# A change to a kernel

A Trainium2 kernel in raw Bass. Each change is traced through the code before it is run; then its result is given, and at the end why.

## The inputs

From the reference program:

~~~python
kernel_name = 'mk_gnn_ffn_d2_gnn_r32_7d6529'
~~~

The reference program's inputs, by name, type and shape:

~~~text
x: float32 [512, 512]
src: int32 [16384]
dst: int32 [16384]
edge_attr_16: float32 [16384, 16]
edge_weight: float32 [16384]
L0_gnn_Wq: float32 [512, 512]
L0_gnn_bq: float32 [512]
L0_gnn_Wk: float32 [512, 512]
L0_gnn_bk: float32 [512]
L0_gnn_Wv: float32 [512, 512]
L0_gnn_bv: float32 [512]
L0_gnn_Wo: float32 [512, 512]
L0_gnn_bo: float32 [512]
L0_gnn_We: float32 [16, 8]
L0_gnn_be: float32 [8]
L0_ffn_router_w: float32 [512, 8]
L0_ffn_router_b: float32 [8]
L0_ffn_gate_up_proj: float32 [8, 512, 2048]
L0_ffn_gate_up_proj_bias: float32 [8, 2048]
L0_ffn_down_proj: float32 [8, 1024, 512]
L0_ffn_down_proj_bias: float32 [8, 512]
L1_gnn_ln_gamma: float32 [512]
L1_gnn_ln_beta: float32 [512]
L1_gnn_cheb_W: float32 [5, 512, 512]
L1_gnn_cheb_b: float32 [512]
L1_gnn_lin_W: float32 [512, 512]
L1_gnn_lin_b: float32 [512]
L1_ffn_Wr: float32 [8, 512]
L1_ffn_br: float32 [8]
L1_ffn_W1: float32 [8, 512, 1024]
L1_ffn_b1: float32 [8, 1024]
L1_ffn_W2: float32 [8, 1024, 512]
L1_ffn_b2: float32 [8, 512]
~~~

## The kernel

This version passes the check below. Parts that the changes do not touch are left out, as marked.

~~~python
from contextlib import ExitStack
import concourse.bass as bass
from concourse import mybir
from concourse.alu_op_type import AluOpType as ALU
ACT = mybir.ActivationFunctionType
F32 = mybir.dt.float32
F16 = mybir.dt.float16
I32 = mybir.dt.int32
U32 = mybir.dt.uint32
AX_X = mybir.AxisListType.X
P = 128
X_SCALE = 16.0
W_SCALE = 256.0
XW_BACK = 1.0 / (X_SCALE * W_SCALE)
# ... lines 15 to 22 left out
        self.eng, self.sem, self.base, self.k = eng, sem, 0, 0
    def add(self, ins):
        self.k += 1
        ins.then_inc(self.sem, 1)
    def link(self, ins):
        self.k += 1
        ins.then_inc(self.sem, 1)
        self.eng.wait_ge(self.sem, self.base + self.k)
def build_network(nc, a, out):
    N, D = a["x"].shape
    T = N // P
    K = D // P
# ... lines 35 to 40 left out
    NE = a["router_b"].shape[0]
    J = a["chunks0"].shape[1]
    W = 64
    S = 160
    TAIL = S - P
    MORE = 2 * N // (S + 1)
    PASSES = NE + MORE
# ... lines 48 to 50 left out
    with ctx:
        def sb(name, shape, dt):
            return ctx.enter_context(nc.sbuf_tensor(name, shape, dt))
        def sem(name):
            return ctx.enter_context(nc.semaphore(name))
        KB = 256
        r_stage = sb("r_stage", [P, 24 * KB], F32)
        r_split = sb("r_split", [P, 48 * KB], F32)
        r_gnn = sb("r_gnn", [P, 48 * KB], F32)
        r_work = sb("r_work", [P, 28 * KB], F32)
        r_mid = sb("r_mid", [P, 16 * KB], F32)
# ... lines 62 to 64 left out
        diag = sb("diag", [P, T, P], F32)
        def view(region, start_kb, n, dt, pattern=None, **sizes):
            per = 2 if dt == F16 else 1
            ap = region[:, int(start_kb * KB):int(start_kb * KB) + n // per]
            if dt != F32:
                ap = ap.bitcast(dt)
            return ap.rearrange(pattern, **sizes) if pattern else ap
        xT_hi = view(r_xT, 0, K * N, F16, "p (k n) -> p k n", k=K)
        xT_lo = view(r_xT, 4, K * N, F16, "p (k n) -> p k n", k=K)
        adj = view(r_split, 40, T * N, F32, "p (t n) -> p t n", t=T)
        lap_hi = view(r_lap, 0, T * N, F16, "p (t n) -> p t n", t=T)
        lap_lo = view(r_lap, 4, T * N, F16, "p (t n) -> p t n", t=T)
# ... lines 77 to 115 left out
        prob = [view(r_work, 4 * b, H * P, F32, "p (h j k) -> p h j k", h=H, j=GP) for b in range(2)]
# ... lines 117 to 135 stand in the diff
        bk_lo = view(r_work, 4, T * D, F16, "p (t d) -> p t d", t=T)
        xT_f = [view(r_work, 2 * k, N, F32) for k in range(K)]
# ... lines 138 to 140 left out
        ones = sb("ones", [P, P], F32)
# ... lines 142 to 164 left out
        ndinv = sb("ndinv", [P, T], F32)
# ... lines 166 to 188 left out
        chosen = sb("chosen", [P, T, NE], F16)
        place = sb("place", [P, T, NE], F32)
        before_me = sb("before_me", [P, P], F16)
        ones_h = sb("ones_h", [P, P], F16)
# ... lines 193 to 203 left out
        xe = sb("xe", [P, 8], F32)
# ... lines 205 to 219 stand in the diff
        pb = [ctx.enter_context(nc.psum_tensor(f"pb{i}", [P, 512], F32)) for i in range(8)]
# ... lines 221 to 264 left out
        o_psum = sem("o_psum")
# ... lines 266 to 268 left out
        x1_ready = sem("x1_ready")
# ... lines 270 to 273 left out
        lapf_ready = sem("lapf_ready")
        laphi_ready = sem("laphi_ready")
        laplo_ready = sem("laplo_ready")
# ... lines 277 to 283 left out
        list_ready = sem("list_ready")
# ... lines 285 to 287 left out
        xnhi_ready = sem("xnhi_ready")
# ... lines 289 to 295 stand in the diff
        term_ready = sem("term_ready")
# ... lines 297 to 300 left out
        class Expert:
# ... lines 302 to 332 left out
            def hid_bank(self, part, b):
                return pb[b][:, OFF * part:OFF * part + S]
# ... lines 335 to 340 left out
            def hid_w(self, ap, part, k):
                o = part * K * P + k * P
                return ap[:, o:o + P]
# ... lines 344 to 348 left out
        ex = [Expert(f) for f in range(2)]
        AHEAD = 4
        LAG = 3
        block = ctx.enter_context(nc.Block())
        def bc(ap, pos, n):
            shape = list(ap.shape)
            u = ap.unsqueeze(pos)
            shape.insert(pos, n)
            return u.to_broadcast(shape)
        def slot_bank(s):
            return pb[7][0:P if s == 0 else TAIL, 416 + 4 * s:418 + 4 * s]
        def at_slot(p, s):
            n = P if s == 0 else TAIL
            return slots[0:n, bass.ds(p, 1), s, 1:2].rearrange("p e c -> p (e c)")
        def at_expert(ap, e, col):
# ... lines 364 to 384 stand in the diff
            for dst, name in ((src_i, "src"), (dst_i, "dst"), (w_f, "edge_weight")):
                sp.dma_start(dst, a[name].rearrange("(c p) -> c p", p=P)).then_inc(edges_in, 16)
            for m, name in enumerate(("Wq", "Wk", "Wv", "Wo")):
                sp.dma_start(w_raw[m].rearrange("p (k n) -> p k n", k=K),
                             a[name].rearrange("(k p) n -> p k n", p=P)).then_inc(wraw_in[m], 16)
                if m == 0:
                    sp.dma_start(attr, a["attr"]).then_inc(attr_in, 16)
# ... lines 392 to 394 left out
            def load_chunk(x, e, w, c):
                if not (isinstance(e, int) and e == 0 and c < 4):
                    sp.wait_ge(x.whi, e * J + (c - 3))
                    sp.wait_ge(x.wlo, e * J + (c - 3))
# ... lines 399 to 406 stand in the diff
                    sp.dma_start(rows[:, t, :], x_sb[:, t, :]).then_inc(x_kept[f], 16)
                for s, n in enumerate((P, TAIL)):
                    o = N + 1 + s * P
# ... lines 410 to 446 stand in the diff
            for t in range(T):
# ... lines 448 to 454 stand in the diff
            with sp.Fori(1, NE) as e:
# ... lines 456 to 458 left out
            sp.wait_ge(ex[1].y_free, last + 2)
            sp.dma_start(out, x_dram[1][1:N + 1, :]).then_inc(out_done, 16)
            sp.wait_ge(out_done, 16)
        @block.gpsimd
        def _(pool):
# ... lines 464 to 533 left out
            def send_all(f):
# ... lines 535 to 546 stand in the diff
            send_all(0)
# ... lines 548 to 552 left out
        def _(act):
# ... lines 554 to 576 left out
            def weight_hi(x, e, c):
                act.wait_ge(x.w_in[c % 4], e * 32 + (c // 4 + 1) * 16)
                if not (isinstance(e, int) and e == 0 and c < J):
                    act.wait_ge(x.down, e * J + (c - J + 1))
                nc.scalar.activation(x.hi(c), x.stage(c), ACT.Copy, scale=W_SCALE).then_inc(x.whi, 1)
            x_hi(0)
            for m in range(4):
                act.wait_ge(wraw_in[m], 16)
                nc.scalar.activation(qkvo_hi[m], w_raw[m].rearrange("p (k n) -> p k n", k=K), ACT.Copy,
                                     scale=W_SCALE).then_inc(qw_hi, 1)
# ... lines 587 to 599 left out
            def sources(i, b, free):
# ... lines 601 to 608 left out
                for c in range(AC):
                    act.wait_ge(off_ready, i * (2 * AC) + (b * AC + c + 1))
                    nc.scalar.activation(src_hot[b][:, c, :], src_off[:, c, :], ACT.Relu, bias=ones[:, 0:1],
                                         scale=-1.0).then_inc(hot_act, 1)
# ... lines 613 to 635 left out
            def head_out(t):
# ... lines 637 to 639 left out
                nc.scalar.activation(oT_hi[t % 2], pb[t % 2][:, :].rearrange("p (k n) -> p k n", k=K), ACT.Copy,
                                     scale=X_SCALE).then_inc(ohi_ready, 1)
# ... lines 642 to 646 left out
            x_hi(1)
# ... lines 648 to 660 stand in the diff
                    if not (first and j < 2):
                        act.wait_ge(x.act, s - 1)
                    nc.scalar.activation(gl_b[b], x.hid_bank(0, b), ACT.Gelu_apprx_sigmoid,
                                         bias=at_expert(bias[0], e, j), scale=XW_BACK).then_inc(x.gate, 1)
                else:
                    if not (first and j < 2):
# ... lines 667 to 687 stand in the diff
                    nc.scalar.activation(yT[:, d, :], out_bank(d), ACT.Identity,
                                         bias=at_expert(bias[x.f], p, x.out_col + d), scale=XW_BACK / SHARE)\
                        .then_inc(x.yt_act, 1)
            def weigh(x, p):
                act.wait_ge(x.y_psum, p + 1)
                act.wait_ge(x.slots_ready, p + 1)
# ... lines 694 to 728 stand in the diff
                                     scale=cols[:, 2, k:k + 1]).then_inc(xf_ready, 1)
                act.wait_ge(xf_ready, k + 1)
                nc.scalar.activation(xT_hi[:, k, :], xT_f[k], ACT.Copy).then_inc(xhi_ready, 1)
            act.wait_ge(ex[0].down, last * J + J)
            for c in range(AHEAD):
                weight_hi(ex[1], 0, c)
            for i in range(4):
                for t in range(T):
                    act.wait_ge(term_ready, T * i + t + 1)
                    if i >= 1:
# ... lines 739 to 744 stand in the diff
            nc.scalar.activation(logit[:, :, :], logit[:, :, :], ACT.Exp).then_inc(rt_exp, 1)
            experts(1)
        @block.vector
        def _(dve):
# ... lines 749 to 779 left out
            def weight_lo(x, e, c):
                dve.wait_ge(x.whi, e * J + (c + 1))
                V.scalar_tensor_tensor(x.lo(c), x.stage(c), W_SCALE, x.hi(c), ALU.mult, ALU.subtract)\
                    .then_inc(x.wlo, 1)
# ... lines 784 to 967 left out
            def choose(f):
# ... lines 969 to 987 left out
                V.tensor_scalar(chosen[:, :, :], comb[:, :, :], 0.0, None, ALU.not_equal).then_inc(comb_ready, 1)
                dve.wait_ge(comb_ready, f + 1)
            def split_shares(a, b):
                ch.link(V.tensor_scalar(share[:, :, 0, a:b], combp[:, :, a:b], SHARE, None, ALU.mult))
                ch.link(V.scalar_tensor_tensor(share[:, :, 1, a:b], combp[:, :, a:b], SHARE, share[:, :, 0, a:b],
                                               ALU.mult, ALU.subtract))
# ... lines 994 to 1000 stand in the diff
                ch.link(V.tensor_copy(combp[:, :, 0:NE], comb[:, :, :]))
# ... lines 1002 to 1012 stand in the diff
                ch.link(V.tensor_scalar(code[:, :], first8[:, :], -1.0, float(3 * NE), ALU.mult, ALU.add))
                for m in range(3):
# ... lines 1015 to 1020 stand in the diff
                ch.add(V.tensor_reduce(list_f[:, 16:17], list_f[:, 0:8], AX_X, ALU.add))
# ... lines 1022 to 1037 stand in the diff
                dve.wait_ge(list_ready, f + 1)
            def to_slots(x, e):
                if not (isinstance(e, int) and e == 0):
                    dve.wait_ge(x.slots_psum, e)
                for t in range(T):
                    ins = V.tensor_scalar(to_slot[:, t, :], iota_n[:, 0:S], at_pass(placep, t, e), None,
                                          ALU.is_equal)
                ins.then_inc(x.slot_ready, 1)
# ... lines 1046 to 1055 stand in the diff
                dve.wait_ge(x.slots_psum, e + 1)
                V.tensor_copy(slots[:, bass.ds(e, 1), 0, :].rearrange("p e c -> p (e c)"), slot_bank(0))
                V.tensor_copy(slots[0:TAIL, bass.ds(e, 1), 1, :].rearrange("p e c -> p (e c)"), slot_bank(1))\
                    .then_inc(x.slots_ready, 1)
            def turn_in(x, p):
                dve.wait_ge(x.down, (p + 1) * J)
# ... lines 1062 to 1064 left out
            def weigh(x, p):
# ... lines 1066 to 1068 left out
                V.tensor_scalar(y_sb[0:TAIL, 1, :], pb[5][0:TAIL, :], at_slot(p, 1), None, ALU.mult)\
                    .then_inc(x.y_dve, 1)
            def logits(f):
                dve.wait_ge(rt_psum, f + 1)
                V.scalar_tensor_tensor(logit[:, :, :], pb[2][:, 0:T * NE].rearrange("p (t e) -> p t e", t=T), XW_BACK,
                                       bc(rt_b[f][:, :], 1, T), ALU.mult, ALU.add).then_inc(rt_logit, 1)
                dve.wait_ge(rt_logit, 1 if f == 0 else 3)
# ... lines 1076 to 1139 stand in the diff
                dve.wait_ge(xhi_ready, 2 * K + k + 1)
                V.tensor_tensor(xT_lo[:, k, :], xT_f[k], xT_hi[:, k, :], ALU.subtract).then_inc(xlo_ready, 1)
# ... lines 1142 to 1152 left out
            def term_lo(i, t):
                dve.wait_ge(bhi_ready, T * i + t + 1)
                V.scalar_tensor_tensor(bk_lo[:, t, :], bk[i % 2][:, t, :], B_SCALE if i < 3 else B_SCALE / 2,
                                       bk_hi[:, t, :], ALU.mult, ALU.subtract).then_inc(blo_ready, 1)
            for i in range(4):
                for t in range(T):
                    term(i, t)
# ... lines 1160 to 1165 stand in the diff
                if i == 2:
# ... lines 1167 to 1192 left out
        def _(pe):
            MM = nc.tensor.matmul
            def mm3(o, sh, sl, mh, ml, start, stop):
                MM(o, sh, mh, start=start, stop=False)
                MM(o, sh, ml, start=False, stop=False)
                return MM(o, sl, mh, start=False, stop=stop)
# ... lines 1199 to 1323 left out
            for t in range(T + 2):
                if t < T:
                    transpose_prob(t)
                if 1 <= t <= T:
# ... lines 1328 to 1336 stand in the diff
                for t in range(T):
# ... lines 1338 to 1341 left out
                last.then_inc(rt_psum, 1)
# ... lines 1343 to 1354 stand in the diff
                pe.wait_ge(x.aux_ready, e + 1)
                for s in range(2):
                    at = slice(P * s, min(P * s + P, S))
                    for t in range(T):
                        for part in range(2):
# ... lines 1360 to 1385 stand in the diff
                    pe.wait_ge(x.act, s - 1)
                if j == 0:
                    pe.wait_ge(x.xghi, 2 * e + 2)
                    pe.wait_ge(x.xglo, 2 * e + 2)
# ... lines 1390 to 1403 stand in the diff
                    wh, wl = x.out_w(x.hi(j), d), x.out_w(x.lo(j), d)
                    o = out_bank(d)
                    MM(o, wh, ah_b[j % 4], start=j == 0 and d % 2 == 0, stop=False, skip_group_check=True)
                    MM(o, wh, al_b[j % 4], start=False, stop=False, skip_group_check=True)
# ... lines 1408 to 1448 stand in the diff
            route(0)
# ... lines 1450 to 1457 stand in the diff
                        last = mm3(pb[bank + t][:, :], xT_hi[:, k, at], xT_lo[:, k, at], cheb_at(m, k, 0),
                                   cheb_at(m, k, 1), k == 0, stop and k == K - 1)
# ... lines 1460 to 1465 stand in the diff
                    at = slice(t * P, (t + 1) * P)
# ... lines 1467 to 1493 left out
def kernel(**inputs):
# ... lines 1495 to 1499 left out
    E, J, P = 8, 8, 128
    def into(w):
        return w.reshape(E, 4, P, J, P).transpose(0, 3, 2, 1, 4).reshape(E, J, P, 4 * P)
    gu, down = g["L0_ffn_gate_up_proj"], g["L0_ffn_down_proj"].reshape(E, J, P, 512)
# ... lines 1504 to 1530 left out
~~~

## The check

Each version is built for the chip and then run in the instruction-level simulator with its race detector on. The run must end, and the outputs must be finite and agree with the reference within bounds. A version can fail by a data race, a semaphore race, a deadlock, NaN or inf, wrong values, a read of memory that it has not written, or a refusal by the build. The simulator fills memory that was never written with NaN and refuses most reads of bytes that still belong to an earlier tile.

## Change 1, to the kernel above

~~~diff
--- before.py
+++ after.py
@@ -117,19 +117,25 @@
         probT = [view(r_work, 8 + 4 * b, H * P, F32, "p (h q) -> p h q", h=H) for b in range(2)]
         oT_hi = [view(r_work, 16 + 2 * b, K * P, F16, "p (k n) -> p k n", k=K) for b in range(2)]
         oT_lo = [view(r_work, 17 + 2 * b, K * P, F16, "p (k n) -> p k n", k=K) for b in range(2)]
-        lap_f = [view(r_work, 2 * t, N, F32) for t in range(T)]
+        lap_f = [view(r_gnn, 2 * t, N, F32) for t in range(T)]
         gl_b = [view(r_work, 0.625 * b, S, F32) for b in range(2)]
         ac_b = [view(r_work, 1.25 + 0.625 * b, S, F32) for b in range(2)]
         ah_b = [view(r_work, 2.5 + 0.3125 * b, S, F16) for b in range(4)]
         al_b = [view(r_work, 3.75 + 0.3125 * b, S, F16) for b in range(4)]
         yT = view(r_work, 5, K * S, F32, "p (k s) -> p k s", k=K)
-        xg_hi = view(r_work, 8, K * S, F16, "p (k s) -> p k s", k=K)
-        xg_lo = view(r_work, 9.25, K * S, F16, "p (k s) -> p k s", k=K)
+        xg_hi = [view(r_work, 8 + 8 * b, K * S, F16, "p (k s) -> p k s", k=K) for b in range(2)]
+        xg_lo = [view(r_work, 9.25 + 8 * b, K * S, F16, "p (k s) -> p k s", k=K) for b in range(2)]
         to_slot = view(r_work, 10.5, T * S, F16, "p (t s) -> p t s", t=T)
         y_sb = view(r_work, 12, 2 * D, F32, "p (s d) -> p s d", s=2)
         xn_hi = view(r_mid, 8, T * D, F16, "p (t d) -> p t d", t=T)
         xn_lo = view(r_mid, 12, T * D, F16, "p (t d) -> p t d", t=T)
-        cheb_raw = view(r_mid, 0, K * D, F32, "p (k n) -> p k n", k=K)
+        CHEB_ORDER = (4, 3, 2, 1, 0, 5)
+        cheb_raw = {4: view(r_gnn, 8, K * D, F32, "p (k n) -> p k n", k=K),
+                    3: view(r_gnn, 16, K * D, F32, "p (k n) -> p k n", k=K),
+                    1: view(r_gnn, 40, K * D, F32, "p (k n) -> p k n", k=K),
+                    2: view(r_split, 24, K * D, F32, "p (k n) -> p k n", k=K),
+                    0: view(r_split, 32, K * D, F32, "p (k n) -> p k n", k=K),
+                    5: view(r_split, 40, K * D, F32, "p (k n) -> p k n", k=K)}
         cheb_all = r_gnn[:, :].bitcast(F16)
         bk = [view(r_mid, 8 * b, T * D, F32, "p (t d) -> p t d", t=T) for b in range(2)]
         bk_hi = view(r_work, 0, T * D, F16, "p (t d) -> p t d", t=T)
@@ -205,15 +211,15 @@
         base8 = sb("base8", [P, 8], F32)
         is_xe = sb("is_xe", [P, MORE, NE], F32)
         xsel = sb("xsel", [P, T, MORE, NE], F32)
-        placep = sb("placep", [P, T, PASSES + 1], F32)
-        combp = sb("combp", [P, T, PASSES + 1], F32)
-        share = sb("share", [P, T, 2, PASSES + 1], F16)
+        placep = sb("placep", [P, T, PASSES + 2], F32)
+        combp = sb("combp", [P, T, PASSES + 2], F32)
+        share = sb("share", [P, T, 2, PASSES + 2], F16)
         aux = sb("aux", [P, T, 2, 2], F16)
-        slots = sb("slots", [P, PASSES + 1, 2, 2], F32)
+        slots = sb("slots", [P, PASSES + 2, 2, 2], F32)
         vacant = sb("vacant", [P, 2], F32)
         spare_i = sb("spare_i", [P, 2], I32)
         spare_row = sb("spare_row", [P, 2], F32)
-        rows_i = sb("rows_i", [P, PASSES + 1, 2], U32)
+        rows_i = sb("rows_i", [P, PASSES + 2, 2], U32)
         list_f = sb("list_f", [1, 24], F32)
         list_i = [sb(f"list_i{f}", [1, 24], I32) for f in range(2)]
         x_dram = [nc.dram_tensor(f"x_dram{f}", [N + 1 + S, D], F32, kind="Internal").ap() for f in range(2)]
@@ -289,7 +295,7 @@
         xnlo_ready = sem("xnlo_ready")
         late_in = sem("late_in")
         moe_tables = sem("moe_tables")
-        cheb_in = sem("cheb_in")
+        cheb_in = [sem(f"cheb_in{m}") for m in range(K + 2)]
         cheb_hi = sem("cheb_hi")
         cheb_lo = sem("cheb_lo")
         term_psum = sem("term_psum")
@@ -364,21 +370,19 @@
             return ap[:, bass.ds(e, 1), col:col + 1].rearrange("p e c -> p (e c)")
         def at_pass(ap, t, e):
             return ap[:, t:t + 1, bass.ds(e, 1)].rearrange("p t e -> p (t e)")
-        def further(f, eng, body):
+        def count_more(f, eng):
             eng.wait_ge(list_ready, f + 1)
-            some = eng.value_load(list_i[f][0:1, 0:1], min_val=0, max_val=1)
-            with eng.If(some):
-                with eng.Fori(NE, PASSES) as e:
-                    here = eng.value_load(list_i[f][0:1, bass.ds(e - NE, 1)], min_val=0, max_val=1)
-                    with eng.If(here):
-                        body(e)
-        def number_last(f, eng):
-            return eng.value_load(list_i[f][0:1, 16:17], min_val=0, max_val=MORE) + (NE - 1)
+            return eng.value_load(list_i[f][0:1, 16:17], min_val=0, max_val=MORE)
+        def further(eng, n, body):
+            with eng.If(n > 0):
+                with eng.Fori(0, MORE // 2) as i:
+                    with eng.If(n > i * 2):
+                        body(i * 2 + NE, 0)
+                    with eng.If(n > i * 2 + 1):
+                        body(i * 2 + (NE + 1), 1)
         def cheb_at(m, k, part):
             o = (m * 2 + part) * (K * D) + k * D
             return cheb_all[:, o:o + D]
-        def cheb_part(m, k, part):
-            return cheb_all[:, bass.ds(m * (2 * K * D) + (part * K * D + k * D), D)]
         @block.sync
         def _(sp):
             sp.dma_start(x_sb[:, :, :], a["x"].rearrange("(t p) d -> p t d", p=P)).then_inc(x_in, 16)
@@ -399,8 +403,7 @@
                 s = chunks[x.f].rearrange("e j p n -> p e j n")[:, bass.ds(w, 1), c:c + 1, :]
                 sp.dma_start(x.stage(c), s.rearrange("p e j n -> p (e j n)")).then_inc(x.w_in[c % 4], 16)
             def load_matrix(m):
-                s = a["cheb_lin"].rearrange("m (k p) n -> p m k n", p=P)[:, bass.ds(m, 1), :, :]
-                sp.dma_start(cheb_raw, s.rearrange("p m k n -> p (m k) n")).then_inc(cheb_in, 16)
+                sp.dma_start(cheb_raw[m], a["cheb_lin"][m].rearrange("(k p) n -> p k n", p=P)).then_inc(cheb_in[m], 16)
             def keep_x(f):
                 rows = x_dram[f][1:N + 1, :].rearrange("(t p) d -> p t d", p=P)
                 for t in range(T):
@@ -410,37 +413,30 @@
                     sp.dma_start(x_dram[f][o:o + n, :], x_sb[0:n, 0, :]).then_inc(x_kept[f], 16)
             def more_experts(f):
                 x = ex[f]
-                sp.wait_ge(list_ready, f + 1)
+                n = count_more(f, sp)
                 w = sp.value_load(list_i[f][0:1, 8:9], min_val=0, max_val=NE - 1)
                 for c in range(AHEAD):
                     load_chunk(x, NE, w, c)
-                def body(e):
+                def body(e, par):
                     w = sp.value_load(list_i[f][0:1, bass.ds(e - NE + 8, 1)], min_val=0, max_val=NE - 1)
                     for c in range(AHEAD, J):
                         load_chunk(x, e, w, c)
                     v = sp.value_load(list_i[f][0:1, bass.ds(e - NE + 9, 1)], min_val=0, max_val=NE - 1)
                     for c in range(AHEAD):
                         load_chunk(x, e + 1, v, c)
-                further(f, sp, body)
-                return number_last(f, sp)
+                further(sp, n, body)
+                return n + (NE - 1)
             for c in range(J):
                 load_chunk(ex[0], 0, 0, c)
             sp.wait_ge(x1_ready, T)
             keep_x(0)
             for c in range(J):
                 load_chunk(ex[0], 1, 1, c)
-                if c == 5:
-                    sp.wait_ge(o_psum, T)
-                    load_matrix(0)
-            with sp.Fori(2, NE - 1) as e:
-                for c in range(J):
-                    load_chunk(ex[0], e, e, c)
-                    if c == 5:
-                        sp.wait_ge(cheb_hi, (e - 1) * K)
-                        sp.wait_ge(cheb_lo, (e - 1) * K)
-                        load_matrix(e - 1)
-            for c in range(J):
-                load_chunk(ex[0], NE - 1, NE - 1, c)
+            for m, e0, e1 in ((4, 2, 4), (3, 4, 6), (1, 6, NE)):
+                load_matrix(m)
+                with sp.Fori(e0, e1) as e:
+                    for c in range(J):
+                        load_chunk(ex[0], e, e, c)
             last = more_experts(0)
             sp.wait_ge(ex[0].y_free, last + 2)
             rows = x_dram[0][1:N + 1, :].rearrange("(t p) d -> p t d", p=P)
@@ -448,7 +444,12 @@
                 sp.dma_start(x_sb[:, t, :], rows[:, t, :]).then_inc(x_back, 16)
             sp.wait_ge(ex[0].whi, last * J + (J + AHEAD))
             sp.wait_ge(ex[0].wlo, last * J + (J + AHEAD))
-            for c in range(J):
+            load_matrix(2)
+            for c in range(AHEAD):
+                load_chunk(ex[1], 0, 0, c)
+            load_matrix(0)
+            load_matrix(5)
+            for c in range(AHEAD, J):
                 load_chunk(ex[1], 0, 0, c)
             sp.wait_ge(xn_ready, 4 * T)
             keep_x(1)
@@ -535,12 +536,10 @@
                 nc.gpsimd.memset(settled[:, f, 0:1], 0.0).then_inc(ex[f].y_free, 1)
                 for e in range(NE):
                     send_back(f, e)
-                pool.wait_ge(list_ready, f + 1)
-                some = pool.value_load(list_i[f][0:1, 0:1], min_val=0, max_val=1)
-                with pool.If(some):
+                n = count_more(f, pool)
+                with pool.If(n > 0):
                     for i in range(MORE):
-                        here = pool.value_load(list_i[f][0:1, i:i + 1], min_val=0, max_val=1)
-                        with pool.If(here):
+                        with pool.If(n > i):
                             send_back(f, NE + i)
                         nc.gpsimd.memset(settled[:, f, 1 + PASSES + i:2 + PASSES + i], 0.0)
             inv_sqrt(1)
@@ -648,13 +647,15 @@
             node_hi(0)
             act.wait_ge(rt_logit, 2)
             nc.scalar.activation(tw[:, :, 1], rsum[:, :], ACT.Exp).then_inc(rt_exp, 1)
-            for t in range(T):
-                act.wait_ge(lapf_ready, t + 1)
-                nc.scalar.activation(lap_hi[:, t, :], lap_f[t], ACT.Copy).then_inc(laphi_ready, 1)
-            def expert_step(x, e, j, matrix=False):
+            def act_hi(x, s, j, early):
+                act.wait_ge(x.act, s + 1)
+                if not early:
+                    act.wait_ge(x.down, s - 3)
+                nc.scalar.activation(ah_b[j % 4], ac_b[j % 2], ACT.Copy,
+                                     scale=X_SCALE * XW_BACK if x.f == 0 else X_SCALE).then_inc(x.ahi, 1)
+            def expert_step(x, e, j, par, first=False):
                 b, s = j % 2, e * J + j
-                first = isinstance(e, int) and e == 0
-                if j == 0 and not first:
+                if j == 3 and not first:
                     turn_in(x, e - 1)
                 act.wait_ge(x.hid_psum, s + 1)
                 if x.f == 0:
@@ -667,21 +668,17 @@
                         act.wait_ge(x.alo, s - 1)
                     nc.scalar.activation(ac_b[b], x.hid_bank(0, b), ACT.Gelu, bias=at_expert(bias[1], e, j),
                                          scale=XW_BACK).then_inc(x.act, 1)
-                if j == 2 and not first:
+                if not (first and j == 0):
+                    act_hi(x, s - 1, (j - 1) % J, first and j < 5)
+                if first and x.f == 0 and j == 2:
+                    act.wait_ge(lapf_ready, T)
+                if first and x.f == 1 and j == 0:
+                    act.wait_ge(cheb_lo, (K + 2) * K)
+                weight_hi(x, e, j + AHEAD)
+                if j == 4:
+                    gathered_hi(x, e + 1, 1 - par)
+                if j == 6 and not first:
                     weigh(x, e - 1)
-                weight_hi(x, e, j + AHEAD)
-                if matrix and 2 <= j < 2 + K:
-                    if j == 2:
-                        act.wait_ge(cheb_in, e * 16)
-                    nc.scalar.activation(cheb_part(e - 1, j - 2, 0), cheb_raw[:, j - 2, :], ACT.Copy,
-                                         scale=W_SCALE).then_inc(cheb_hi, 1)
-                act.wait_ge(x.act, s + 1)
-                if not (first and j < 4):
-                    act.wait_ge(x.down, s - 3)
-                nc.scalar.activation(ah_b[j % 4], ac_b[b], ACT.Copy,
-                                     scale=X_SCALE * XW_BACK if x.f == 0 else X_SCALE).then_inc(x.ahi, 1)
-                if j == J - 1:
-                    gathered_hi(x, e + 1)
             def turn_in(x, p):
                 act.wait_ge(x.down, (p + 1) * J)
                 for d in range(2):
@@ -694,35 +691,53 @@
                 act.wait_ge(x.y_free, p + 1)
                 nc.scalar.activation(y_sb[:, 0, :], pb[4][:, :], ACT.Identity, scale=at_slot(p, 0))\
                     .then_inc(x.y_act, 1)
-            def gathered_hi(x, e):
+            def gathered_hi(x, e, par):
                 for i in range(2):
                     act.wait_ge(x.xg_psum, e * 4 + (i + 1))
-                    nc.scalar.activation(xg_hi[:, 2 * i:2 * i + 2, :],
+                    nc.scalar.activation(xg_hi[par][:, 2 * i:2 * i + 2, :],
                                          pb[4 + i][:, :].rearrange("p (k n) -> p k n", k=2)[:, :, 0:S],
                                          ACT.Copy).then_inc(x.xghi, 1)
             def experts(f):
                 x = ex[f]
-                gathered_hi(x, 0)
-                if f == 0:
-                    act.wait_ge(laplo_ready, T)
+                gathered_hi(x, 0, 0)
                 for j in range(J):
-                    expert_step(x, 0, j)
-                with act.Fori(1, NE - 1) as e:
+                    expert_step(x, 0, j, 0, True)
+                n = count_more(f, act)
+                with act.Fori(0, NE // 2 - 1) as i:
                     for j in range(J):
-                        expert_step(x, e, j, f == 0)
+                        expert_step(x, i * 2 + 1, j, 1)
+                    for j in range(J):
+                        expert_step(x, i * 2 + 2, j, 0)
                 for j in range(J):
-                    expert_step(x, NE - 1, j)
-                def body(e):
+                    expert_step(x, NE - 1, j, 1)
+                def body(e, par):
                     for j in range(J):
-                        expert_step(x, e, j)
-                further(f, act, body)
-                last = number_last(f, act)
+                        expert_step(x, e, j, par)
+                further(act, n, body)
+                last = n + (NE - 1)
+                act_hi(x, last * J + (J - 1), J - 1, False)
                 turn_in(x, last)
                 weigh(x, last)
                 return last
+            def cheb_part_hi(n):
+                m = CHEB_ORDER[n]
+                act.wait_ge(cheb_in[m], 16)
+                if m in (2, 1):
+                    act.wait_ge(cheb_lo, K * (4 - m))
+                elif m == 0:
+                    act.wait_ge(laplo_ready, T)
+                elif m == K + 1:
+                    act.wait_ge(cheb_lo, K * 4)
+                for k in range(K):
+                    nc.scalar.activation(cheb_at(m, k, 0), cheb_raw[m][:, k, :], ACT.Copy, scale=W_SCALE)\
+                        .then_inc(cheb_hi, 1)
             last = experts(0)
             act.dma_start(cb_bc[:, :], a["cheb_b"].partition_broadcast(P)).then_inc(late_in, 16)
             act.dma_start(lb_bc[:, :], a["lin_b"].partition_broadcast(P)).then_inc(late_in, 16)
+            for t in range(T):
+                nc.scalar.activation(lap_hi[:, t, :], lap_f[t], ACT.Copy).then_inc(laphi_ready, 1)
+            for n in range(2):
+                cheb_part_hi(n)
             for k in range(K):
                 act.wait_ge(xt_psum, 2 * K + k + 1)
                 nc.scalar.activation(xT_f[k], pb[4 + k][:, :], ACT.Identity, bias=cols[:, 3, k:k + 1],
@@ -739,6 +754,7 @@
                         act.wait_ge(term_psum, T * (i + 1))
                     nc.scalar.activation(bk_hi[:, t, :], bk[i % 2][:, t, :], ACT.Copy,
                                          scale=B_SCALE if i < 3 else B_SCALE / 2).then_inc(bhi_ready, 1)
+                cheb_part_hi(i + 2)
             x_hi(3)
             node_hi(1)
             act.wait_ge(rt_logit, 4)
@@ -994,7 +1010,7 @@
             def places(f):
                 dve.wait_ge(moe_tables, 5)
                 dve.wait_ge(place_psum, f + 1)
-                counts = pb[3][:, 0:T * NE].rearrange("p (t e) -> p t e", t=T)
+                counts = pb[2][:, 2 * T * NE:3 * T * NE].rearrange("p (t e) -> p t e", t=T)
                 ch.link(V.scalar_tensor_tensor(place[:, :, :], counts, 1.0, chosen[:, :, :], ALU.add, ALU.mult))
                 ch.link(V.tensor_scalar(placep[:, :, 0:NE], place[:, :, :], 1.0, None, ALU.subtract))
                 to_slots(ex[f], 0)
@@ -1002,11 +1018,11 @@
                 split_shares(0, NE)
                 to_aux(ex[f], 0)
             def find_more(f):
-                counts = pb[3][:, T * NE:(T + 1) * NE]
+                counts = pb[2][:, 3 * T * NE:(3 * T + 1) * NE]
                 for m in range(3):
                     ins = V.tensor_scalar(over[:, m, :], counts, float(S * (m + 1)), None, ALU.is_gt)
                     (ch.add if m < 2 else ch.link)(ins)
-            def list_more(f):
+            def list_codes(f):
                 ch.link(V.tensor_tensor(over[:, :, :], over[:, :, :], rank_c[:, :].rearrange("p (m e) -> p m e", m=3),
                                         ALU.mult))
                 ch.link(V.max(first8[:, :], over[:, :, :].rearrange("p m e -> p (m e)")))
@@ -1015,6 +1031,7 @@
                     ins = V.tensor_scalar(step8[:, :, m], code[:, :], NE * (m + 1) - 0.5, None, ALU.is_gt)
                     (ch.add if m < 2 else ch.link)(ins)
                 ch.link(V.tensor_reduce(depth[:, :], step8[:, :, :], AX_X, ALU.add))
+            def list_experts(f):
                 ch.add(V.tensor_scalar(base8[:, :], depth[:, :], float(S), float(S), ALU.mult, ALU.add))
                 ch.add(V.tensor_scalar(list_f[:, 0:8], first8[0:1, :], 1.0, None, ALU.min))
                 ch.link(V.scalar_tensor_tensor(xe[:, :], depth[:, :], -float(NE), code[:, :], ALU.mult, ALU.add))
@@ -1022,16 +1039,19 @@
                 ch.add(V.tensor_copy(list_f[:, 8:16], xe[0:1, :]))
                 ch.link(V.tensor_tensor(is_xe[:, :, :], bc(iota_e[:, 0:NE], 1, MORE), bc(xe[:, 0:MORE], 2, NE),
                                         ALU.is_equal))
-                ch.add(V.tensor_copy(list_i[f][:, 0:17], list_f[:, 0:17]))
+                ch.link(V.tensor_copy(list_i[f][:, 0:17], list_f[:, 0:17]))
+            def list_places(f):
                 ch.link(V.tensor_tensor(xsel[:, :, :, :], bc(placep[:, :, 0:NE], 2, MORE), bc(is_xe[:, :, :], 1, T),
                                         ALU.mult))
                 ch.link(V.tensor_reduce(placep[:, :, NE:PASSES], xsel[:, :, :, :], AX_X, ALU.add))
-                ch.add(V.tensor_tensor(placep[:, :, NE:PASSES], placep[:, :, NE:PASSES], bc(base8[:, 0:MORE], 1, T),
-                                       ALU.subtract))
+                ch.link(V.tensor_tensor(placep[:, :, NE:PASSES], placep[:, :, NE:PASSES], bc(base8[:, 0:MORE], 1, T),
+                                        ALU.subtract))
+            def list_shares(f):
                 ch.link(V.tensor_tensor(xsel[:, :, :, :], bc(comb[:, :, :], 2, MORE), bc(is_xe[:, :, :], 1, T),
                                         ALU.mult))
                 ch.link(V.tensor_reduce(combp[:, :, NE:PASSES], xsel[:, :, :, :], AX_X, ALU.add))
                 split_shares(NE, PASSES)
+            def list_biases(f):
                 ch.link(V.tensor_tensor(bias_sel[f], bc(bias[f][:, 0:NE, :].rearrange("p e c -> p c e"), 1, MORE),
                                         bc(is_xe[:, :, :], 2, cols_of[f]), ALU.mult))
                 V.tensor_reduce(bias[f][:, NE:PASSES, :], bias_sel[f], AX_X, ALU.add).then_inc(list_ready, 1)
@@ -1046,10 +1066,10 @@
             def to_aux(x, e):
                 V.tensor_copy(aux[:, :, :, 1], share[:, :, :, bass.ds(e, 1)].rearrange("p t s e -> p t (s e)"))\
                     .then_inc(x.aux_ready, 1)
-            def gathered_lo(x, e):
+            def gathered_lo(x, e, par):
                 for i in range(2):
                     dve.wait_ge(x.xg_psum, e * 4 + (i + 3))
-                    V.tensor_copy(xg_lo[:, 2 * i:2 * i + 2, :],
+                    V.tensor_copy(xg_lo[par][:, 2 * i:2 * i + 2, :],
                                   pb[6 + i][:, :].rearrange("p (k n) -> p k n", k=2)[:, :, 0:S])\
                         .then_inc(x.xglo, 1)
             def slots_of(x, e):
@@ -1076,64 +1096,85 @@
             logits(0)
             choose(0)
             places(0)
-            for t in range(T):
+            def laplacian(t):
                 dve.wait_ge(dinv_psum, T)
-                V.scalar_tensor_tensor(lap_f[t], adj[:, t, :], ndinv[:, t:t + 1], pb[1][:, :], ALU.mult, ALU.mult)\
+                V.scalar_tensor_tensor(lap_f[t], adj[:, t, :], ndinv[:, t:t + 1], pb[3][:, :], ALU.mult, ALU.mult)\
                     .then_inc(lapf_ready, 1)
             def laplacian_lo():
                 for t in range(T):
                     dve.wait_ge(laphi_ready, t + 1)
                     V.tensor_tensor(lap_lo[:, t, :], lap_f[t], lap_hi[:, t, :], ALU.subtract)\
                         .then_inc(laplo_ready, 1)
-            def expert_step(x, e, j, matrix=False):
+            def act_lo(x, s, j):
+                dve.wait_ge(x.ahi, s + 1)
+                V.scalar_tensor_tensor(al_b[j % 4], ac_b[j % 2], X_SCALE * XW_BACK if x.f == 0 else X_SCALE,
+                                       ah_b[j % 4], ALU.mult, ALU.subtract).then_inc(x.alo, 1)
+            def expert_step(x, e, j, par, first=False):
                 b, s = j % 2, e * J + j
-                first = isinstance(e, int) and e == 0
-                if j == 0 and not first:
+                if j == 3 and not first:
                     turn_in(x, e - 1)
-                if j == 5:
-                    to_slots(x, e + 1)
-                    to_aux(x, e + 1)
                 if x.f == 0:
+                    if not (first and j < 2):
+                        dve.wait_ge(x.alo, s - 1)
                     dve.wait_ge(x.gate, s + 1)
                     V.scalar_tensor_tensor(ac_b[b], x.hid_bank(1, b), at_expert(bias[0], e, J + j), gl_b[b], ALU.add,
                                            ALU.mult).then_inc(x.act, 1)
-                if j == 2 and not first:
+                if not (first and j == 0):
+                    act_lo(x, s - 1, (j - 1) % J)
+                weight_lo(x, e, j + AHEAD)
+                if j == 4:
+                    gathered_lo(x, e + 1, 1 - par)
+                    slots_of(x, e + 1)
+                if j == 5:
+                    to_slots(x, e + 2)
+                    to_aux(x, e + 2)
+                if j == 6 and not first:
                     weigh(x, e - 1)
-                weight_lo(x, e, j + AHEAD)
-                if matrix and 2 <= j < 2 + K:
-                    dve.wait_ge(cheb_hi, (e - 1) * K + (j - 1))
-                    V.scalar_tensor_tensor(cheb_part(e - 1, j - 2, 1), cheb_raw[:, j - 2, :], W_SCALE,
-                                           cheb_part(e - 1, j - 2, 0), ALU.mult, ALU.subtract).then_inc(cheb_lo, 1)
-                dve.wait_ge(x.ahi, s + 1)
-                V.scalar_tensor_tensor(al_b[j % 4], ac_b[b], X_SCALE * XW_BACK if x.f == 0 else X_SCALE, ah_b[j % 4],
-                                       ALU.mult, ALU.subtract).then_inc(x.alo, 1)
-                if j == J - 1:
-                    gathered_lo(x, e + 1)
-                    slots_of(x, e + 1)
             def experts(f):
                 x = ex[f]
-                gathered_lo(x, 0)
+                gathered_lo(x, 0, 0)
                 slots_of(x, 0)
+                to_slots(x, 1)
+                to_aux(x, 1)
                 find_more(f)
-                if f == 0:
-                    laplacian_lo()
                 for j in range(J):
-                    expert_step(x, 0, j)
-                    if j == 2:
-                        list_more(f)
-                with dve.Fori(1, NE - 1) as e:
+                    if f == 0 and j < 2:
+                        laplacian(2 * j)
+                        laplacian(2 * j + 1)
+                    expert_step(x, 0, j, 0, True)
+                    if 2 <= j < 7:
+                        (list_codes, list_experts, list_places, list_shares, list_biases)[j - 2](f)
+                n = count_more(f, dve)
+                with dve.Fori(0, NE // 2 - 1) as i:
                     for j in range(J):
-                        expert_step(x, e, j, f == 0)
+                        expert_step(x, i * 2 + 1, j, 1)
+                    for j in range(J):
+                        expert_step(x, i * 2 + 2, j, 0)
                 for j in range(J):
-                    expert_step(x, NE - 1, j)
-                def body(e):
+                    expert_step(x, NE - 1, j, 1)
+                def body(e, par):
                     for j in range(J):
-                        expert_step(x, e, j)
-                further(f, dve, body)
-                last = number_last(f, dve)
+                        expert_step(x, e, j, par)
+                further(dve, n, body)
+                last = n + (NE - 1)
+                act_lo(x, last * J + (J - 1), J - 1)
                 turn_in(x, last)
                 weigh(x, last)
+            def laplacian_lo():
+                for t in range(T):
+                    dve.wait_ge(laphi_ready, t + 1)
+                    V.tensor_tensor(lap_lo[:, t, :], lap_f[t], lap_hi[:, t, :], ALU.subtract)\
+                        .then_inc(laplo_ready, 1)
+            def cheb_part_lo(n):
+                m = CHEB_ORDER[n]
+                for k in range(K):
+                    dve.wait_ge(cheb_hi, n * K + k + 1)
+                    V.scalar_tensor_tensor(cheb_at(m, k, 1), cheb_raw[m][:, k, :], W_SCALE, cheb_at(m, k, 0), ALU.mult,
+                                           ALU.subtract).then_inc(cheb_lo, 1)
             experts(0)
+            laplacian_lo()
+            for n in range(2):
+                cheb_part_lo(n)
             dve.wait_ge(x_back, 16 * T)
             layernorm(2, xn, again=True)
             for k in range(K):
@@ -1160,6 +1201,7 @@
                     if t >= 1:
                         term_lo(i, t - 1)
                 term_lo(i, T - 1)
+                cheb_part_lo(i + 2)
                 if i == 0:
                     dve.wait_ge(late_in, 32)
                     ch.link(V.tensor_tensor(x_sb[:, :, :], x_sb[:, :, :], bc(lb_bc[:, :], 1, T), ALU.add))
@@ -1328,9 +1370,10 @@
                     attend(t - 1)
                 if t >= 2:
                     project(t - 2)
+            pe.wait_ge(x1_ready, T)
             for t in range(T):
                 pe.wait_ge(diag_ready, t + 1)
-                MM(pb[1][:, t * P:(t + 1) * P], ones[:, :], diag[:, t, :], start=True, stop=True)\
+                MM(pb[3][:, t * P:(t + 1) * P], ones[:, :], diag[:, t, :], start=True, stop=True)\
                     .then_inc(dinv_psum, 1)
             def route(f):
                 pe.wait_ge(rt_split_lo, 2)
@@ -1343,12 +1386,12 @@
             def positions(f):
                 pe.wait_ge(comb_ready, f + 1)
                 for t in range(T):
-                    o = pb[3][:, t * NE:(t + 1) * NE]
+                    o = pb[2][:, (2 * T + t) * NE:(2 * T + t + 1) * NE]
                     MM(o, before_me[:, :], chosen[:, t, :], start=True, stop=t == 0)
                     for s in range(t):
                         MM(o, ones_h[:, :], chosen[:, s, :], start=False, stop=s == t - 1)
                 for t in range(T):
-                    last = MM(pb[3][:, T * NE:(T + 1) * NE], ones_h[:, :], chosen[:, t, :], start=t == 0,
+                    last = MM(pb[2][:, 3 * T * NE:(3 * T + 1) * NE], ones_h[:, :], chosen[:, t, :], start=t == 0,
                               stop=t == T - 1)
                 last.then_inc(place_psum, 1)
             def slot_rows(x, e):
@@ -1360,26 +1403,24 @@
                             last = MM(slot_bank(s), to_slot[:, t, at], aux[:, t, part, :], start=t + part == 0,
                                       stop=t + part == T)
                 last.then_inc(x.slots_psum, 1)
-            def gather(x, e):
-                pe.wait_ge(x.slot_ready, e + 1)
-                if not (isinstance(e, int) and e < 2):
-                    pe.wait_ge(x.y_act, e - 1)
-                    pe.wait_ge(x.y_dve, e - 1)
-                if not (isinstance(e, int) and e == 0):
-                    pe.wait_ge(x.slots_ready, e)
+            def gather(x, g, first=False):
+                pe.wait_ge(x.slot_ready, g + 1)
+                if not first:
+                    pe.wait_ge(x.xghi, 2 * g)
+                    pe.wait_ge(x.xglo, 2 * g)
+                    pe.wait_ge(x.slots_ready, g)
                 for part, src in enumerate((xn_hi, xn_lo)):
                     for k in range(K):
                         if part == 1 and k == 2:
-                            slot_rows(x, e)
+                            slot_rows(x, g)
                         for t in range(T):
                             o = OFF * (k % 2)
                             last = MM(pb[4 + 2 * part + k // 2][:, o:o + S], src[:, t, k * P:(k + 1) * P],
                                       to_slot[:, t, :], start=t == 0, stop=t == T - 1)
                         if k % 2 == 1:
                             last.then_inc(x.xg_psum, 1)
-            def into_hidden(x, e, j):
+            def into_hidden(x, e, j, par, first=False):
                 b, s = j % 2, e * J + j
-                first = isinstance(e, int) and e == 0
                 pe.wait_ge(x.whi, s + 1)
                 pe.wait_ge(x.wlo, s + 1)
                 if not (first and j < 2):
@@ -1390,14 +1431,14 @@
                 wh, wl = x.hi(j), x.lo(j)
                 for part in range(x.parts):
                     for k in range(K):
-                        last = mm3(x.hid_bank(part, b), x.hid_w(wh, part, k), x.hid_w(wl, part, k), xg_hi[:, k, :],
-                                   xg_lo[:, k, :], k == 0, k == K - 1)
+                        last = mm3(x.hid_bank(part, b), x.hid_w(wh, part, k), x.hid_w(wl, part, k), xg_hi[par][:, k, :],
+                                   xg_lo[par][:, k, :], k == 0, k == K - 1)
                 last.then_inc(x.hid_psum, 1)
-            def out_of_hidden(x, e, j):
+            def out_of_hidden(x, e, j, first=False):
                 s = e * J + j
                 pe.wait_ge(x.ahi, s + 1)
                 pe.wait_ge(x.alo, s + 1)
-                if j == 0 and not (isinstance(e, int) and e == 0):
+                if j == 0 and not first:
                     pe.wait_ge(x.yt_act, 2 * e)
                     pe.wait_ge(x.yt_dve, 2 * e)
                 for d in range(K):
@@ -1408,41 +1449,52 @@
                     last = MM(o, wl, ah_b[j % 4], start=False, stop=j == J - 1, skip_group_check=True)
                 last.then_inc(x.down, 1)
             def turn_out(x, p):
+                pe.wait_ge(x.xghi, 2 * p + 6)
+                turn_last(x, p)
+            def turn_last(x, p):
                 pe.wait_ge(x.yt_act, 2 * p + 2)
                 pe.wait_ge(x.yt_dve, 2 * p + 2)
-                pe.wait_ge(x.xghi, 2 * p + 4)
                 for d in range(K):
                     nc.tensor.transpose(pb[4][:, d * P:(d + 1) * P], yT[:, d, 0:P], ident[:, :])
                 for d in range(K):
                     last = nc.tensor.transpose(pb[5][0:TAIL, d * P:(d + 1) * P], yT[:, d, P:S], ident[:, :])
                 last.then_inc(x.y_psum, 1)
+            def step(x, e, j, par, first=False):
+                into_hidden(x, e, j, par, first)
+                if j == 3:
+                    gather(x, e + 1)
+                if first and x.f == 0 and j == LAG:
+                    pe.wait_ge(lapf_ready, T)
+                if j >= LAG:
+                    out_of_hidden(x, e, j - LAG, first)
+                elif not first:
+                    out_of_hidden(x, e - 1, j + J - LAG)
+                if j == 5 and not first:
+                    turn_out(x, e - 1)
             def experts(f):
                 x = ex[f]
-                def step(e, j):
-                    into_hidden(x, e, j)
-                    if j == 1 and not (isinstance(e, int) and e == 0):
-                        turn_out(x, e - 1)
-                    if j >= LAG:
-                        out_of_hidden(x, e, j - LAG)
-                    if j == J - 1:
-                        gather(x, e + 1)
-                        for i in range(J - LAG, J):
-                            out_of_hidden(x, e, i)
                 pe.wait_ge(xnhi_ready, T * (f + 1))
                 pe.wait_ge(xnlo_ready, T * (f + 1))
-                gather(x, 0)
-                if f == 0:
-                    pe.wait_ge(lapf_ready, T)
+                gather(x, 0, True)
                 for j in range(J):
-                    step(0, j)
-                with pe.Fori(1, NE) as e:
+                    step(x, 0, j, 0, True)
+                n = count_more(f, pe)
+                with pe.Fori(0, NE // 2 - 1) as i:
                     for j in range(J):
-                        step(e, j)
-                def body(e):
+                        step(x, i * 2 + 1, j, 1)
                     for j in range(J):
-                        step(e, j)
-                further(f, pe, body)
-                turn_out(x, number_last(f, pe))
+                        step(x, i * 2 + 2, j, 0)
+                for j in range(J):
+                    step(x, NE - 1, j, 1)
+                def body(e, par):
+                    for j in range(J):
+                        step(x, e, j, par)
+                further(pe, n, body)
+                last = n + (NE - 1)
+                for j in range(J - LAG, J):
+                    out_of_hidden(x, last, j)
+                pe.wait_ge(x.xghi, last * 2 + 4)
+                turn_last(x, last)
             transpose_x(1)
             x_split(1)
             pe.wait_ge(x1_ready, T)
@@ -1450,8 +1502,11 @@
             positions(0)
             experts(0)
             transpose_x(2)
-            pe.wait_ge(laplo_ready, T)
+            pe.wait_ge(cheb_hi, K)
+            pe.wait_ge(cheb_lo, K)
             def through(m, bank, stop):
+                pe.wait_ge(cheb_hi, K * (CHEB_ORDER.index(m) + 1))
+                pe.wait_ge(cheb_lo, K * (CHEB_ORDER.index(m) + 1))
                 for t in range(T):
                     at = slice(t * P, (t + 1) * P)
                     for k in range(K):
@@ -1460,6 +1515,7 @@
                     if stop:
                         last.then_inc(lin_psum, 1)
             def propagate(i, bank):
+                pe.wait_ge(laplo_ready, T)
                 pe.wait_ge(bhi_ready, T * i)
                 pe.wait_ge(blo_ready, T * i)
                 for t in range(T):
~~~

### Trace

1. Diff in order:
 - `lap_f` moves from r_work 0–8 KB to r_gnn 0–8.
 - `xg_hi`/`xg_lo` become pairs at r_work 8 and 16 KB.
 - `cheb_raw` becomes six views in r_gnn and r_split, with one `cheb_in` semaphore each.
 - `placep`, `combp`, `share`, `slots`, `rows_i` gain a column.
 - `further`/`number_last` become a count `n` and a two-parity loop.
 - The sync queue loads matrices 4, 3, 1 among expert chunks, and 2, 0, 5 after.
 - ScalarE/VectorE delay `act_hi`/`act_lo` by one step; `turn_in` goes to j=3, gathers to j=4, `to_slots(e+2)` to j=5, `weigh` to j=6.
 - Counts move from pb[3] to pb[2], dinv from pb[1] to pb[3].
 - PE gathers at j=3, lags the down products across experts, and drops the `y_act`/`y_dve` waits in `gather`.
 - The Chebyshev split moves after experts(0).

2. Matrix storage. One split matrix is 2·4·512·2 B = 8 KB per partition, so matrix m occupies r_gnn 8m to 8m+8. Raw 4 lies in slot 1, raw 3 in slot 2, raw 1 in slot 5, lap_f in slot 0. Does a conversion overwrite a live raw? Order is (4,3,2,1,0,5). m=2 writes 16–24 after `cheb_lo` ≥ 4·2 = 8, so raw 3 is consumed. m=1 writes 8–16 after 12, raw 4 gone. m=0 writes 0–8 after `laplo_ready` T, lap_f gone. m=5 writes 40–48 after 16, and raw 1 was the fourth. Each write has its wait.

3. Raw 2, 0, 5 land in r_split 24–48, where ex[0] weights and adj lived. The loads follow `ex[0].y_free` ≥ last+2 (last expert sent back, so its down products ended) and `whi`/`wlo` ≥ last·J+12. The prefetched chunks 8..11 reuse slots 0–3. For ex[1], chunk 4 waits `cheb_lo` ≥ (K+2)·K = 24 at j=0, all six matrices. The per-slot addresses are in left-out lines; the guards agree with slots laid in order. The adj reads by `laplacian` all precede VectorE step 1, and ScalarE waits `lapf_ready` T before chunk 6.

4. Early `load_matrix(4)` no longer waits `o_psum`. Could attention still use r_gnn 8–16? It follows `load_chunk(ex[0],1,1,7)`, which waits `whi`/`wlo` ≥ 8+4 = 12, reached at step (0,7). PE ran attention before those products. The old readers have ended.

5. Does `lap_f` at r_gnn 0–8 start too early? `laplacian` waits `dinv_psum` T, and PE issues dinv after the attention loop and `pe.wait_ge(x1_ready, T)`. That same wait frees pb[3]. x1 comes from projection, and printed dinv consumers come later, so no cycle appears. Other tenants named in left-out lines (such as `bias_sel`) cannot be checked.

6. pb[2] now holds logits 0–31, prefixes 64–95, totals 96–103. The Trainium skill's PSUM page says `first_mm` clears bits, not data, across the bank; the groups run one after another, and `comb_ready` follows the logits' read. Down products presumably reuse pb[2]/pb[3]: the first waits `alo` ≥ 1, issued after `find_more`, and PE waits `lapf_ready` T at j=3. Order is closed for both banks.

7. Dropped `y_act`/`y_dve` waits: may gather(e+1) overwrite pb[4]/pb[5] while weigh(e−2) reads? Take e=3. PE passes into_hidden(3,3), which needs `whi` and `wlo` ≥ 28. Step (e',j) raises them to 8e'+j+5, so 28 comes from (2,7). On both engines weigh(1) sits at (2,6), before that. The skill's tensor-engine page calls ScalarE and VectorE strict FIFO, and the increment is on an engine instruction. The suspicion closes there. `gather` also waits `xghi`/`xglo` 2g and `slots_ready` g for the previous readers, pb[7] included.

8. turn_out(e−1) at j=5 waits `xghi` ≥ 2(e−1)+6 = 2e+4, which is gathered_hi(e+1). For the end, turn_last(last) follows out_of_hidden(last,7), which needs `ahi`/`alo` last·J+8; those come after weigh(last−1) on each queue.

9. xg parity: expert 0 uses 0; i·2+1 uses 1; 7 uses 1; 8 uses 0. gathered(e+1) writes 1−par only after gather(e+1), behind into_hidden(e−1,7). `to_slot` is rewritten at j=5 after gathered_lo(e+1) saw `xg_psum` 4(e+1)+4, so gather's late blocks have ended.

10. Activation buffers at s=9: VectorE writes ac_b[1] after `alo` ≥ 8, so step 7 was split, and `alo` implies `ahi`. act_hi(8) waits `down` ≥ 5, freeing slot 0 of four. In expert 0, j=5 gives s'=4 and waits `down` 1; earlier ones are exempt. Correct.

11. Deadlock: out(e−1,7) is at PE step (e,2) and needs `ahi`/`alo` 8e, produced at (e,0). turn_in at (e,3) waits `down` 8e, issued before into_hidden(e,3). weight_hi at s waits `down` s−3, issued at PE step s−1. gather(e+1) needs `slot_ready` e+2: to_slots(e+1) at (e−1,5), or the preamble for 1. gathered_hi at j=4 precedes turn_out at j=5, which precedes weigh at j=6. `list_ready` comes at (0,6), before every count. No circle.

12. Indices: N=512 with S=160 gives MORE=6, PASSES=14. to_slots(e+2) reaches 15 at e=13, width 16. Columns 14–15 are read only for n ≥ 5; their memset is not printed. Columns 8–13 are filled by `list_places` before (0,7). `list_i` is now linked after `list_f`.

13. GNN order: ScalarE converts n=0,1, then n=i+2 after term i. through(m) waits K·(index+1). Raws 2, 0, 5 are requested before the blocked ex[1] chunks 4–7, so the sync queue cannot starve ScalarE. The order of `through` calls is partly left out but fits (4,3,2,1,0,5).

14. Weighing: no fault follows from the printed lines. The riskiest access is gather's reuse of pb[4]/pb[5], closed by `whi`/`wlo` in into_hidden(e,3). The remaining risk is hidden tenants of r_gnn 0–8 or r_work 16–18.5, or an unset last column. The forecast is a pass.

Verdict before the run: it passes the check (chance of passing: 75 in 100).

### Result

The version passed the check. It also gave the right result on a Trainium2 chip.

## Why change 1 passed

A near version failed with a data race:

~~~text
RaceCondition: Single-core race (core 0)
WRITE(r_work) without proper synchronization with prior op READ(r_work) which is DVE instruction #421, but this WRITE is only synchronized with DVE instructions through #416.
Prior Instruction I-4874 : DVE TensorScalarPtr wait:S[f0_ahi_ready]>=1 out=[dt.float16@r_work_set+1920:[[14336, 128], [1, 160]]] in=[dt.float32@r_work_set+320:[[7168, 128], [1, 160]], 0.00390625, dt.float16@r_work_set+1280:[[14336, 128], [1, 160]]] op0=AluOpType.mult reverse0=False op1=AluOpType.subtract reverse1=False apply_transpose=False is_tensor_scalar_addr=False is_scalar_tensor_tensor=True is_tensor_tensor_scan=False negate_second_output=False  update:S[f0_alo_ready]++1
[cut]
~~~

From that version to this one:

~~~diff
--- before.py
+++ after.py
@@ -1115,4 +1115,6 @@
                     turn_in(x, e - 1)
                 if x.f == 0:
+                    if not (first and j < 2):
+                        dve.wait_ge(x.alo, s - 1)
                     dve.wait_ge(x.gate, s + 1)
                     V.scalar_tensor_tensor(ac_b[b], x.hid_bank(1, b), at_expert(bias[0], e, J + j), gl_b[b], ALU.add,
~~~

The change makes VectorE issue `act_lo(x, s - 1, (j - 1) % J)` after the step's `ac_b[b]` write. The half that it reads is rewritten at the next step. Added `dve.wait_ge(x.alo, s - 1)` keeps that right: at s=2 it waits for `alo` ≥ 1, so act_lo(0) has finished reading ac_b[0].

The near version lacks that wait. Its message names a read waiting `f0_ahi_ready` ≥ 1 at r_work float offset 320 (1.25 KB, ac_b[0]) and writing fp16 offset 1920 (3.75 KB, al_b[0]): act_lo(0). The writer is cut off; the only line that differs is a wait in front of VectorE's own `ac_b[b]` write, which first rewrites that half at s=2. The remaining wait, `dve.wait_ge(x.gate, s + 1)`, reaches back through ScalarE only to `act` ≥ 1, from before act_lo(0).

In the old kernel act_lo(0) stood before act(1). ScalarE waited `act.wait_ge(x.act, s + 1)` (2 at s=1) before gate(2), so `gate` ≥ 3 implied that act_lo(0) was done.

The rule, that a later VectorE write must be synchronized with VectorE's earlier read of the same bytes, comes from the message. The Trainium skill's VectorE page shows stale same-engine read-after-write. The near version on a chip: not run.

The trace in hindsight. Step 10 decided the near version's case: at s=9 the wait is `alo` ≥ 8, so act_lo(7) has read ac_b[1]. It did not ask what had guarded this before. Step 7 closes the other large risk: 24+3+1 = 28, and (2,7) gives 16+7+5 = 28, after weigh(1).

Steps 3, 5, 6, 12 and 13 rest in part on left-out lines: weight addresses, other r_gnn tenants, the bank of the down products ("presumably"), the last column's memset and the order of `through` calls. The pass settles these for the drawn inputs; whether n reached 5, and so read column 14, or 6, and so read column 15 too, is not shown.

To carry over. When a reader of a double buffer is moved behind the next step's write on the same engine, recheck whether the cross-engine waits that ordered it before the slot's reuse still reach past it, or whether it has its own semaphore wait.
